# A change to a kernel

A Trainium2 kernel in raw Bass. Each change is traced through the code before it is run; then its result is given, and at the end why.

## The inputs

From the reference program:

~~~python
kernel_name = 'mk_seq_postln_d1_jaxref_r8_516b1a'
~~~

The reference program's inputs, by name, type and shape:

~~~text
L0_attn_X: float32 [8, 512, 128]
L0_attn_W_in: float32 [644, 128]
L0_attn_conv_w: float32 [384, 4]
L0_attn_conv_b: float32 [384]
L0_attn_dt_bias: float32 [4]
L0_attn_A_log: float32 [4]
L0_attn_D: float32 [4]
L0_attn_norm_w: float32 [256]
L0_attn_W_out: float32 [128, 256]
L0_ffn_w_qkv: float32 [128, 384]
L0_ffn_w_o: float32 [128, 128]
L0_ffn_g1: float32 [128]
L0_ffn_b1: float32 [128]
L0_ffn_wg: float32 [128, 8]
L0_ffn_w1: float32 [8, 128, 512]
L0_ffn_bb1: float32 [8, 512]
L0_ffn_w2: float32 [8, 512, 128]
L0_ffn_bb2: float32 [8, 128]
L0_ffn_g2: float32 [128]
L0_ffn_b2: float32 [128]
~~~

## The kernel

This version passes the check below. Parts that the changes do not touch are left out, as marked.

~~~python
import numpy as np
import concourse.bass as bass
from concourse import mybir
from contextlib import ExitStack
F32 = mybir.dt.float32
BF16 = mybir.dt.bfloat16
U32 = mybir.dt.uint32
ALU = mybir.AluOpType
ACT = mybir.ActivationFunctionType
AX = mybir.AxisListType
P = 128
BATCH, SEQ, D = 8, 512, 128
TILES = SEQ // P
EPS = 1e-5
DI, NS, MH, HD, TAPS = 256, 64, 4, 64, 4
# ... lines 16 to 18 left out
class Row:
    def __init__(self, it, p):
        self.it, self.p = it, p
    def __call__(self, per, k):
        return self.it * (2 * per) + (self.p * per + k)
# ... lines 24 to 39 left out
        self.row, self.n = row, 0
# ... lines 41 to 51 left out
def mamba_layer(nc, X, W_in, conv_w, conv_b, dt_bias, A_log, Dskip, norm_w, W_out, x1_dram):
    sems = []
    with ExitStack() as ctx:
        def sb(name, shape, dt=F32):
            return ctx.enter_context(nc.sbuf_tensor(name, shape, dt))
# ... lines 57 to 74 left out
        after = sb("after", [P, P])
# ... lines 76 to 114 left out
        ps = ctx.enter_context(nc.psum_tensor("psA", [P, 8, 512], F32))
        def bank(k, n=1):
            return ps[:, k:k + n, :].rearrange("p k n -> p (k n)")
# ... lines 118 to 365 left out
        def _(dve):
# ... lines 367 to 453 left out
            def states(row):
# ... lines 455 to 460 left out
                for c in range(1, TILES - 1):
# ... lines 462 to 466 left out
                    src = bank(2)[0:NS, DI:2 * DI] if c == 1 else bank(3)[0:NS, 0:DI]
                    nc.vector.tensor_tensor(hs[0:NS, c + 1, :], hs[0:NS, c + 1, :], src, ALU.add).then_inc(h_ready, 1)
# ... lines 469 to 701 left out
BASE = [0, E * REGION[0] + P]
# ... lines 703 to 711 left out
BIAS = D + FC
AH, DH = 16, 8
# ... lines 714 to 716 left out
GROUPS = AH // 4
VW = 32
def qkv_projection(nc, x1_dram, w_qkv, q_parts, k_parts, v_dram):
    sems = []
    with ExitStack() as ctx:
        def sb(name, shape, dt=F32):
            return ctx.enter_context(nc.sbuf_tensor(name, shape, dt))
# ... lines 724 to 737 left out
        ps = ctx.enter_context(nc.psum_tensor("psB0", [P, 8, 512], F32))
# ... lines 739 to 779 left out
        def _(act):
            def xT_copy(it, p):
# ... lines 782 to 785 left out
                nc.scalar.activation(xT[q][:, :], ps[:, 4 * q, :], ACT.Copy).then_inc(xT_sb, 1)
            def body(it, p, first, last):
# ... lines 788 to 791 left out
                for n, name in enumerate("qk"):
                    act.wait_ge(proj_ps, row(3, n + 1))
                    nc.scalar.activation(part[name][q][:, 0, :], ps[:, 4 * q + 1 + n, :], ACT.Copy,
                                         scale=SCALE[name]).then_inc(first_part, 1)
                act.wait_ge(proj_ps, row(3, 3))
                nc.scalar.activation(v[q][:, :, :].rearrange("p t n -> p (t n)"), ps[:, 4 * q + 3, :], ACT.Copy).then_inc(v_sb, 1)
# ... lines 798 to 803 left out
        def _(dve):
# ... lines 805 to 807 left out
            for it in range(0, BATCH // 2):
                for p in range(2):
                    row = Row(it, p)
                    dve.wait_ge(third_part, it * 4)
                    for n, name in enumerate("qk"):
                        dve.wait_ge(first_part, row(2, n + 1))
                        nc.vector.scalar_tensor_tensor(out=rest[name][p][:, :], in0=ps[:, 4 * p + 1 + n, :], scalar=SCALE[name],
# ... lines 815 to 820 left out
        def _(pe):
# ... lines 822 to 824 left out
            def turn(it, p):
# ... lines 826 to 829 left out
                for t in range(TILES):
                    ins = nc.tensor.transpose(ps[:, 4 * q, t * P:(t + 1) * P], x1[q][:, t, :], ident[:, :])
                ins.then_inc(xT_ps, 1)
            def body(it, p, first, last):
# ... lines 834 to 840 left out
                for n in range(2):
                    nc.tensor.matmul(ps[:, 4 * q + 1 + n, :], wqk[:, n, :, :].rearrange("p d h -> p (d h)"), xT[q][:, :],
                                     start=True, stop=True).then_inc(proj_ps, 1)
                for t in range(TILES):
                    ins = nc.tensor.matmul(ps[:, 4 * q + 3, t * P:(t + 1) * P], xT[q][:, t * P:(t + 1) * P],
# ... lines 846 to 850 left out
MAX_UNITS = [(qt, 4 * g + h, n) for g in range(GROUPS) for qt, n in ((0, 4), (1, 2), (2, 1), (3, 1)) for h in range(0, 4, n)]
EXP_UNITS = [(g, kt, h, n) for g in range(GROUPS) for kt, n in ((0, 1), (1, 1), (2, 2), (3, 4)) for h in range(0, 4, n)]
NMAX, NEXP, STEPS = len(MAX_UNITS), len(EXP_UNITS), GROUPS * TILES
EXP_COUNT = NEXP + 1
# ... lines 855 to 857 left out
PLACES = [("copy last pv", 0, 5), ("last heads", GROUPS - 1, 6), ("last divide", GROUPS - 1, 7), ("out", 0, 8), ("copy out", 0, 9),
          ("spread v", 0, 10), ("wo", 0, 10), ("residual", 0, 11), ("rstd", 0, 12), ("normalise", 0, 14), ("gain", 0, 15),
          ("copy pv", 0, 16), ("heads", 0, 17), ("divide", 0, 18), ("turn h", 0, 20), ("copy h", 0, 21), ("logits", 0, 22),
          ("copy pv", 1, 27), ("heads", 1, 28), ("divide", 1, 29), ("gate", 0, 31), ("ranks", 0, 32),
          ("max rows", 0, 38), ("copy pv", 2, 38), ("split max", 0, 39), ("heads", 2, 41), ("divide", 2, 42)]
# ... lines 863 to 871 left out
TAIL = {"copy last pv": 1, "last heads": 1, "last divide": 2, "out": 2, "copy out": 3, "wo": 3, "residual": 4, "rstd": 4, "normalise": 5,
# ... lines 873 to 881 left out
def schedule(b):
    out, done = [], 0
    last_unit = {g * TILES + kt: u for u, (g, kt, _, _) in enumerate(EXP_UNITS)}
    for slot in range(NEXP):
        out.append(("exp", slot))
        upto = min(NMAX, (slot + 1) * NMAX // MAX_DONE_AT)
        out += [("max", u) for u in range(done, upto)]
        done = upto
        out += [("last pv", s) for s, u in last_unit.items() if u + PV_LAG == slot + NEXP]
# ... lines 891 to 894 left out
        out += [("late scatter", i) for i, at in enumerate(SCATTER_AT) if at == slot + NEXP]
# ... lines 896 to 900 left out
    assert done == NMAX
    return out
def after():
    out = []
    for beat in range(AFTER_BEAT, max(NORM_AT) + 10):
# ... lines 906 to 908 left out
        out += [("late scatter", i) for i, k in enumerate(SCATTER_AT) if k == at + NEXP]
        if at == 0:
            out += [("last pv", g * TILES + kt) for u, (g, kt, h, n) in enumerate(EXP_UNITS) if h + n == 4 and u + PV_LAG >= NEXP]
        out += [(what, GROUPS - 1 if what in ("last heads", "last divide") else 0) for what, k in TAIL.items() if k == at]
# ... lines 913 to 922 left out
def exps_done(row, u):
    return row(EXP_COUNT, EXP_COUNT if u == NEXP - 1 else 0 if u == -1 else u + 1 if u >= 0 else u)
def repeated(ap, n):
    return bass.AP(tensor=ap.tensor, offset=ap.offset, ap=[[0, n]] + [list(x) for x in ap.ap])
def attention_and_experts(nc, x1_dram, q_parts, k_parts, v_dram, w_o, g1, b1, wg, w1, bb1, w2, bb2, g2, b2, slots, results, out):
    sems = []
    with ExitStack() as ctx:
        def sb(name, shape, dt=F32):
            return ctx.enter_context(nc.sbuf_tensor(name, shape, dt))
# ... lines 932 to 964 left out
        rstd = sb("rstd_c", [P, TILES])
        wgs = sb("wgs", [P, E])
        before16, ones16 = sb("before16", [P, P], BF16), sb("ones16", [P, P], BF16)
        rank = sb("rank", [P, E])
        count = pair("count", [P, E])
        rows_of = sb("rows_of", [P, TOPK, ALL_TILES])
        fill_at, fill_idx = pair("fill_at", [P, E]), pair("fill_idx", [P, E], U32)
        filler, nowhere = sb("filler", [P, PAY]), sb("nowhere", [P, 1])
        pay = [pair(f"pay{k}_", [P, TILES, PAY]) for k in range(TOPK)]
        hT = sb("hT_r", [P, SEQ])
        lg, lg2, key = sb("lg", [P, TILES, E]), sb("lg2", [P, TILES, E]), sb("key", [P, TILES, E])
        m = [sb(f"m{k}", [P, TILES, 1]) for k in range(TOPK)]
        kmax = sb("kmax", [P, TILES, 1])
        sel = sb("sel", [P, TOPK, TILES, E])
        cnt = sb("cnt", [P, TILES + 1, E], BF16)
        ex, den = sb("ex", [P, TILES]), sb("den_r", [P, TILES])
        pos = sb("pos", [P, TILES, E])
        pick = sb("pick", [P, TOPK, TILES, E])
        idx = pair("idx", [P, TOPK, TILES], U32)
        J, M = max(PART_TILES), [TILES * rows for rows in PART_ROWS]
        full, passed = [sb(f"full{g}", [1, E, M[g]]) for g in range(2)], sb("passed", [1, E, max(M)])
        table = sb("table", [1, 4, JOBS], U32)
        need, upto = sb("need", [1, E, 1]), sb("upto_p", [1, E + 1])
        number, ids = sb("number", [1, J]), sb("ids", [1, E])
        cmp = sb("cmp", [1, J, E])
        whose, begin, live, slot = sb("whose", [1, J, 1]), sb("begin", [1, J, 1]), sb("live", [1, J, 1]), sb("slot", [1, J, 1])
        h_all = sb("h_all", [P, ALL_TILES, D])
        w2s = sb("w2s", [P, E * F])
        biases = sb("biases", [P, E, BIAS])
        b2b, g2b = sb("b2b", [P, D]), sb("g2b", [P, D])
        hin = [sb(f"hin{k}", [P, PAY]) for k in range(RING)]
        y = [sb(f"y_e{k}", [P, D]) for k in range(RING)]
        hTe = pair("hT_e", [P, P])
        def over(at, end, *what):
            made = []
            for name, shape in what:
                made.append(nc.alloc_sbuf_tensor_at(name, shape, F32, offset=at))
                at += 4 * int(np.prod(shape[1:]))
            assert at <= end, (at, end)
            return made
        w1t = over(first_qk, first_qk + 8192, *[(f"w1t{k}", [P, F]) for k in range(4)])
        pre = over(first_qk + 8192, first_qk + 12288, *[(f"pre{k}", [P, FC, P]) for k in range(2)])
        gT = over(first_qk + 12288, first_qk + 16384, *[(f"gT{k}", [P, FC, P]) for k in range(2)])
        ys = over(first_qk + 16384, first_qk + 24576, *[(f"ys{k}", [P, TOPK, TILES, D]) for k in range(2)])
        x1r = over(first_qk + 24576, past_qk, *[(f"x1r{k}", [P, TILES, D]) for k in range(2)])
        s0, s1, n1, n2, rl, o = [over(second_qk + 4096 * k, first_qk, *[(f"{n}{q}_l", [P, TILES, D]) for q in range(2)])
                                 for k, n in enumerate(("s0", "s1", "n1", "n2", "r", "o"))]
# ... lines 1012 to 1018 stand in the diff
        def y_bank(j):
# ... lines 1020 to 1026 stand in the diff
        s_ps, mx_ready = sem("s_ps"), sem("mx_ready")
        mxT_ps, mpart_ready, mrows = sem("mxT_ps"), sem("mpart_ready"), [sem(f"mrows{p}") for p in range(2)]
        e_ps, exp_ready, masked, pv_ps = sem("e_ps"), sem("exp_ready"), sem("masked"), sem("pv_ps")
        oT_sb, oTt_ps, otok_ready = sem("oT_sb"), sem("oTt_ps"), sem("otok_ready")
        oT2_ps, oT2_sb, o_ps, x1r_loaded = sem("oT2_ps"), sem("oT2_sb"), sem("att_o_ps"), sem("x1r_loaded")
        r_ready, var_ready, rstd_ready, nrm_ready = sem("att_r"), sem("att_var"), sem("att_rstd"), sem("att_nrm")
        gain_done, h_ready = sem("gain_done"), sem("att_h_ready")
        wg_loaded, moe_loaded, route_consts = sem("wg_loaded"), sem("moe_loaded_early"), sem("route_constants")
        hT_ps, hT_sb, lg_ps, ids_ready = sem("hT_ps"), sem("hT_sb"), sem("lg_ps"), sem("ids_ready")
        chosen, gate_exp, pos_ps = sem("chosen"), sem("gate_exp"), sem("pos_ps")
        copied = [sem(f"copied{p}") for p in range(2)]
        scattered = [sem(f"scattered{b}") for b in range(BATCH)]
        planned, filled, dead_filled = [sem(f"planned{g}") for g in range(2)], [sem(f"filled{g}") for g in range(2)], sem("dead_filled")
        dve_own = sem("dve_own_c")
        biases_loaded = sem("moe_biases")
        h_loaded, stored = [sem(f"slots_loaded{k}") for k in range(RING)], [sem(f"results_stored{k}") for k in range(RING)]
        w1_loaded = [sem(f"w1_loaded{k}") for k in range(4)]
        ehT_ps, ehT_sb, up_ps, pre_ready, g_ready = sem("ehT_ps"), sem("ehT_sb"), sem("up_ps"), sem("pre_ready"), sem("g_ready")
        y_ps, y_ready, gated = sem("y_ps"), sem("ey_ready"), sem("gated")
        moe_in, x1_in, out_stored = [[sem(f"{n}{p}") for p in range(2)] for n in ("moe_loaded", "x1_in", "out_stored")]
        half_sum, sum_ready, x1_shifted = sem("moe_half_sum"), sem("moe_sum"), sem("x1_shifted")
        stats_ready, lvar_ready = [sem(f"lstats{k}") for k in range(2)], [sem(f"lvar_ready{k}") for k in range(2)]
        eps_added, lrstd_ready = [sem(f"leps{k}") for k in range(2)], [sem(f"lrstd_ready{k}") for k in range(2)]
        shift_ready = [sem(f"lshift{k}") for k in range(2)]
        n1_ready, gain_ready, lr_ready, o_ready = sem("ln1_ready"), sem("lgain_ready"), sem("lr_ready"), sem("o_ready")
        pool_passed, dve_passed, pe_passed = sem("pool_passed_c"), sem("dve_passed_c"), sem("pe_passed_c")
        block = ctx.enter_context(nc.Block())
        x1_rows = x1_dram.rearrange("b (t p) d -> b p t d", p=P)
        v_rows = v_dram.rearrange("b (t p) d -> b p t d", p=P)
        def wait(eng, sem, value):
            if value > 0:
                eng.wait_ge(sem, value)
        def offset(eng, row, j, bound):
            return eng.value_load(table[0:1, row, j:j + 1], min_val=0, max_val=bound)
        def part(b):
            return 0 if b < SPLIT else 1
        def times(it, p):
            return it + p // 2 + 1
        def row_tiles(it, p):
            return bass.ds(it * (2 * TILES) + p * TILES, TILES)
        QK_LOADS = 2 * PARTS * 16
        def load_group(sp, it, p, g):
            q, src, heads = p % 2, it * 2 + p, slice(4 * g, 4 * g + 4)
            for s in range(PARTS):
                at = s * PARTS * DH
                sp.dma_start(qx[q][at:at + PARTS * DH, heads, :],
                             q_parts[src].rearrange("j (d h) n -> (j d) h n", d=DH)[:, heads, :]).then_inc(qk_loaded[q][g], 16)
                k = k_parts[src, s].rearrange("(d h) n -> d h n", d=DH)[:, heads, :]
                sp.dma_start(kx[q][at:at + PARTS * DH, heads, :], repeated(k, PARTS)).then_inc(qk_loaded[q][g], 16)
        def load_v(sp, it, p):
            sp.dma_start(vtok[p % 2][:, :, :], v_rows[it * 2 + p]).then_inc(v_loaded[p % 2], 16)
        def store_max(sp, it, p):
            row, q = Row(it, p), p % 2
            sp.wait_ge(mpart_ready, row(4, 4))
            for s in range(PARTS):
                sp.dma_start(qx[q][QK_ROWS + s:QK_ROWS + s + 1, :, :].rearrange("p h (t n) -> p (h t) n", n=P),
                             mparts[:, s, :]).then_inc(mrows[q], 16)
        def copy_h(sp, it, p):
            q = p % 2
            sp.wait_ge(h_ready, Row(it, p)(1, 1))
            sp.dma_start(pay[0][q][:, :, 0:D], pay[1][q][:, :, 0:D]).then_inc(copied[q], 16)
            sp.dma_start(h_all[:, row_tiles(it, p), :], pay[1][q][:, :, 0:D]).then_inc(copied[q], 16)
        @block.sync
        def _(sp):
            for g in range(GROUPS):
                load_group(sp, 0, 0, g)
            load_v(sp, 0, 0)
            sp.dma_start(wo[:, :], w_o).then_inc(w_loaded, 16)
            sp.dma_start(g1b[:, :], over_partitions(g1)).then_inc(w_loaded, 16)
            sp.dma_start(b1b[:, :], over_partitions(b1)).then_inc(w_loaded, 16)
            sp.dma_start(wgs[:, :], wg).then_inc(wg_loaded, 16)
            sp.wait_ge(kones_made, 1)
            for q in range(2):
                sp.dma_start(kx[q][QK_ROWS:MAX_ROWS, :, :], kones[:, :].unsqueeze(1).broadcast_to([PARTS, AH, SEQ])).then_inc(kones_loaded, 16)
            for g in range(GROUPS):
                load_group(sp, 0, 1, g)
            load_v(sp, 0, 1)
            store_max(sp, 0, 0)
            def body(it, p, first, loads, last):
# ... lines 1106 to 1112 left out
                for g in range(GROUPS):
                    if g == GROUPS - 1 and not last:
                        store_max(sp, it, p + 1)
                    if loads:
                        sp.wait_ge(e_ps, row(NEXP, (g + 1) * NEXP // GROUPS))
# ... lines 1118 to 1160 left out
            def load_norm(b):
                q = b % 2
                if b in (0, SPLIT):
# ... lines 1164 to 1166 left out
                    if b == 0:
                        sp.wait_ge(e_ps, BATCH * NEXP)
# ... lines 1169 to 1177 left out
            sp.wait_ge(e_ps, (BATCH - 1) * NEXP)
# ... lines 1179 to 1199 left out
        def _(pool):
# ... lines 1201 to 1287 left out
                pool.wait_ge(eps_added[k], b + 1)
                nc.gpsimd.tensor_tensor(lrs[k][q][:, :], lrs[k][q][:, :], minus_half[:, :], ALU.pow).then_inc(lrstd_ready[k], 1)
            def gain2(b):
                q = b % 2
                if b >= 2:
                    wait_apart(pool, lr_ready, b - 1, pool_passed)
                pool.wait_ge(n1_ready, b + 1)
                nc.gpsimd.tensor_tensor(n2[q][:, :, :], n1[q][:, :, :], g2b[:, :].unsqueeze(1).broadcast_to([P, TILES, D]),
                                        ALU.mult).then_inc(gain_ready, 1)
            def body(it, p, first, last, items):
                row = Row(it, p)
                for what, n in items:
                    if what == "exp":
                        g, kt, h0, heads = EXP_UNITS[n]
                        if h0 + heads == 4:
                            step = g * TILES + kt
                            wait_apart(pool, exp_ready, exps_done(row, n), pool_passed)
                            nc.gpsimd.affine_select(out=pb[step % PBUF][:, :, 0:P], in_=pb[step % PBUF][:, :, 0:P],
                                                    compare_op=ALU.is_ge, fill=0.0, base=0,
                                                    pattern=[[0, 4], [1, P]], channel_multiplier=-1).then_inc(masked, 1)
                    elif what == "spread v" and not last:
                        if not first:
                            pool.wait_ge(pv_ps, row(STEPS, 0))
                        spread_v(pool, it, p + 1)
                    elif what == "rstd" and not first:
                        norm(it, p - 1)
                    elif what == "gain" and not first:
                        gain(it, p - 1)
                    elif what == "scatter" and not first:
                        scatter(it, p - 1, n)
                    elif what == "late scatter" and it * 2 + p >= 2:
                        scatter((it * 2 + p - 2) // 2, p % 2, n)
                    elif what == "fill":
                        fill(part(it * 2 + p - 1 if it * 2 + p == BATCH else 0), n)
                    elif what == "beat" and 0 <= n - 2 < JOBS:
                        store_result(n - 2)
                    elif what == "shift x1":
                        shift_x1(n)
                    elif what == "rstd 1":
                        last_rstd(n, 0)
                    elif what == "gain 2":
                        gain2(n)
                    elif what == "rstd 2":
                        last_rstd(n, 1)
            all_items(pool, body)
        @block.scalar
        def _(act):
            def exp_unit(row, u):
                g, kt, h0, heads = EXP_UNITS[u]
                step, width = g * TILES + kt, SEQ - kt * P
                src = ps[:, E_BANK + u % E_BANKS, 0:heads * width].rearrange("p (h n) -> p h n", n=width)
                act.wait_ge(e_ps, row(NEXP, u + 1))
                used = row(STEPS, step + 1 - PBUF)
                if not (isinstance(used, int) and used <= 0):
                    act.wait_ge(pv_ps, used)
                nc.scalar.activation(pb[step % PBUF][:, h0:h0 + heads, 0:width], src, ACT.Exp).then_inc(exp_ready, 2 if u == NEXP - 1 else 1)
            def oT_copy(row, g):
                act.wait_ge(pv_ps, row(STEPS, TILES * g + TILES))
                act.wait_ge(oTt_ps, row(GROUPS, g))
                nc.scalar.activation(oT[:, :], ps[:, PV_BANK, :], ACT.Copy).then_inc(oT_sb, 1)
            def oT2_copy(row):
                act.wait_ge(oT2_ps, row(1, 1))
                act.wait_ge(o_ps, row(1, 0))
                nc.scalar.activation(oT2[:, :], ps[:, MISC, :], ACT.Copy).then_inc(oT2_sb, 1)
            def hT_copy(it, p):
                row, q = Row(it, p), p % 2
                act.wait_ge(hT_ps, row(1, 1))
                act.wait_ge(lg_ps, row(1, 0))
                nc.scalar.activation(hT[:, :], ps[:, MISC, :], ACT.Copy).then_inc(hT_sb, 1)
                act.wait_ge(h_ready, row(1, 1))
                for k in range(TOPK):
                    nc.scalar.activation(pay[k][q][:, :, D:D + 1].bitcast(U32).rearrange("p t a -> p (t a)"), rows_of[:, k, row_tiles(it, p)],
                                         ACT.Copy).then_inc(ids_ready, 1)
            def gate(row):
                act.wait_ge(chosen, row(CHAIN, DIFFERENCE))
                nc.scalar.activation(ex[:, :], den[:, :], ACT.Exp).then_inc(gate_exp, 1)
            def turned(j):
                act.wait_ge(ehT_ps, j + 1)
                wait(act, up_ps, j - 1)
                nc.scalar.activation(hTe[j % 2][:, :], ps[:, ht_bank(j), 0:P], ACT.Copy).then_inc(ehT_sb, 1)
            def gelu(j):
                act.wait_ge(pre_ready, j + 1)
                wait(act, y_ps, j - 1)
                nc.scalar.activation(gT[j % 2][:, :, :], pre[j % 2][:, :, :], ACT.Gelu_apprx_tanh).then_inc(g_ready, 1)
            def gate_result(j):
                act.wait_ge(y_ready, j + 1)
                nc.scalar.activation(y[j % RING][:, :], y[j % RING][:, :], ACT.Copy, scale=hin[j % RING][:, D + 1:D + 2]).then_inc(gated, 1)
            def first_norm(b):
                q = b % 2
                act.wait_ge(shift_ready[0], b + 1)
                wait(act, gain_ready, b - 1)
                for t in range(TILES):
                    ins = nc.scalar.activation(n1[q][:, t, :], s1[q][:, t, :], ACT.Identity, bias=shift[0][q][:, t:t + 1],
                                               scale=lrs[0][q][:, t:t + 1])
                ins.then_inc(n1_ready, 1)
            def second_norm(b):
                q = b % 2
                act.wait_ge(shift_ready[1], b + 1)
                wait(act, out_stored[q], 16 * (b // 2))
                for t in range(TILES):
                    ins = nc.scalar.activation(o[q][:, t, :], rl[q][:, t, :], ACT.Identity, bias=shift[1][q][:, t:t + 1],
                                               scale=lrs[1][q][:, t:t + 1])
                ins.then_inc(o_ready, 1)
            act.wait_ge(route_consts, CONSTS)
            def body(it, p, first, last, items):
                row, before = Row(it, p), Row(it, p - 1)
                for what, n in items:
                    if what == "exp":
                        exp_unit(row, n)
                    elif what == "copy pv":
                        oT_copy(row, n)
                    elif what == "copy last pv" and not first:
                        oT_copy(before, GROUPS - 1)
                    elif what == "copy out" and not first:
                        oT2_copy(before)
                    elif what == "copy h" and not first:
                        hT_copy(it, p - 1)
                    elif what == "gate" and not first:
                        gate(before)
                    elif what == "beat":
                        if 0 <= n + 2 < JOBS:
                            turned(n + 2)
                        if 0 <= n + 1 < JOBS:
                            gelu(n + 1)
                        if 0 <= n - 1 < JOBS:
                            gate_result(n - 1)
                    elif what == "norm 1":
                        first_norm(n)
                    elif what == "norm 2":
                        second_norm(n)
            all_items(act, body)
        @block.vector
        def _(dve):
            nc.vector.memset(kones[:, :], 1.0).then_inc(kones_made, 1)
            for q in range(2):
                nc.vector.memset(vx[q][:, :, :, :], 0.0).then_inc(vx_made, 1)
            dve.wait_ge(vx_made, 2)
            for q in range(2):
                nc.vector.memset(vx[q][:, :, :, DH:DH + 1], 1.0).then_inc(vx_made, 1)
            def max_unit(row, u, banks=S_BANKS):
                qt, h0, heads = MAX_UNITS[u]
                width = (qt + 1) * P
                dve.wait_ge(s_ps, row(NMAX, u + 1))
                nc.vector.tensor_reduce(mx[:, h0:h0 + heads, qt],
                                        ps[:, S_BANK + u % banks, 0:heads * width].rearrange("p (h n) -> p h n", n=width),
                                        AX.X, ALU.max).then_inc(mx_ready, 1)
            def max_rows(row, it, p):
                q = p % 2
                src = ps[0:TILES * AH, MISC, 0:P]
                dve.wait_ge(mxT_ps, row(1, 1))
                if not (isinstance(it, int) and times(it, p - 1) <= 0):
                    dve.wait_ge(mrows[1 - q], times(it, p - 1) * 16 * PARTS)
                nc.vector.tensor_scalar(mparts[:, 0, :], src, -1.0, None, ALU.mult).then_inc(mpart_ready, 1)
                dve.wait_ge(mpart_ready, row(4, 1))
                nc.vector.scalar_tensor_tensor(out=mrest[:, :], in0=src, scalar=-1.0, in1=mparts[:, 0, :],
                                               op0=ALU.mult, op1=ALU.subtract).then_inc(mpart_ready, 1)
                dve.wait_ge(mpart_ready, row(4, 2))
                nc.vector.tensor_copy(mparts[:, 1, :], mrest[:, :]).then_inc(mpart_ready, 1)
                dve.wait_ge(mpart_ready, row(4, 3))
                nc.vector.tensor_tensor(mparts[:, 2, :], mrest[:, :], mparts[:, 1, :], ALU.subtract).then_inc(mpart_ready, 1)
            def heads(row, g):
                src = ps[:, MISC, :].rearrange("p (t r n) -> p t r n", t=TILES, r=4)
                dve.wait_ge(oTt_ps, row(GROUPS, g + 1))
                dve.wait_ge(otok_ready, row(2 * GROUPS, 2 * g))
                nc.vector.reciprocal(rc[:, :, :, :], src[:, :, :, DH:DH + 1]).then_inc(otok_ready, 1)
                dve.wait_ge(otok_ready, row(2 * GROUPS, 2 * g + 1))
                if g == 0:
                    dve.wait_ge(oT2_ps, row(1, 0))
                nc.vector.tensor_tensor(otok[:, :, g * 32:(g + 1) * 32].rearrange("p t (r d) -> p t r d", r=4),
                                        src[:, :, :, 0:DH], rc[:, :, :, :].broadcast_to([P, TILES, 4, DH]),
                                        ALU.mult).then_inc(otok_ready, 1)
            def residual(row):
                dve.wait_ge(o_ps, row(1, 1))
                dve.wait_ge(x1r_loaded, row(16, 16))
                nc.vector.tensor_tensor(r[:, :, :].rearrange("p t n -> p (t n)"), ps[:, MISC, :],
                                        r[:, :, :].rearrange("p t n -> p (t n)"), ALU.add).then_inc(r_ready, 1)
                dve.wait_ge(r_ready, row(1, 1))
                for t in range(TILES):
                    ins = nc.vector.bn_stats(bst[:, t, :], r[:, t, :])
                ins.then_inc(dve_own, 1)
                dve.wait_ge(rstd_ready, row(2, 0))
                wait_apart(dve, dve_own, row(1, 1), dve_passed)
                for t in range(TILES):
                    ins = nc.vector.bn_aggr(mv[:, t, :], bst[:, t, :])
                ins.then_inc(var_ready, 1)
            def normalise(row):
                dve.wait_ge(var_ready, row(1, 1))
                dve.wait_ge(rstd_ready, row(2, 2))
                for t in range(TILES):
                    ins = nc.vector.tensor_scalar(r[:, t, :], r[:, t, :], mv[:, t, 0:1], rstd[:, t:t + 1],
                                                  ALU.subtract, ALU.mult)
                ins.then_inc(nrm_ready, 1)
            def choose(it, p, i):
                row, q = Row(it, p), p % 2
                v = nc.vector
# ... lines 1483 to 1485 left out
                if i == 0:
                    dve.wait_ge(lg_ps, row(1, 1))
                    ins = v.tensor_copy(lg[:, :, :].rearrange("p t e -> p (t e)"), ps[:, MISC, 0:TILES * E])
# ... lines 1489 to 1509 left out
                elif i == 14:
                    dve.wait_ge(pos_ps, row(1, 1))
                    ins = v.tensor_tensor(pos[:, :, :], ps[:, MISC, 0:TILES * E].rearrange("p (t e) -> p t e", e=E),
                                          by_tile(count[part(it * 2 + p)][:, :].unsqueeze(1)), ALU.add)
                elif i == 15:
                    ends = count[part(it * 2 + p)]
                    ins = v.tensor_tensor(ends[:, :], ps[:, MISC, TILES * E:(TILES + 1) * E], ends[:, :], ALU.add)
# ... lines 1517 to 1534 left out
            def plan(g, i):
# ... lines 1536 to 1577 left out
                else:
                    row, src, number_, op = {21: (0, slot, BASE[g], ALU.add), 23: (1, whose, BIAS, ALU.mult),
                                             24: (2, whose, F, ALU.mult), 25: (3, whose, P, ALU.mult)}[i]
                    ins = v.tensor_scalar(table[:, row, FIRST_TILE[g]:FIRST_TILE[g] + n], src[:, 0:n, 0], float(number_), None, op)
# ... lines 1582 to 1588 left out
            def bias(j):
# ... lines 1590 to 1594 left out
                nc.vector.tensor_tensor(pre[j % 2][:, :, :], ps[:, UP_BANK + j % 2, :].rearrange("p (c n) -> p c n", c=FC),
                                        flat[:, bass.ds(at + D, FC)].unsqueeze(2).broadcast_to([P, FC, P]),
                                        ALU.add).then_inc(pre_ready, 1)
            def result(j):
# ... lines 1599 to 1601 left out
                nc.vector.tensor_tensor(y[j % RING][:, :], ps[:, y_bank(j), 0:D], flat[:, bass.ds(at, D)],
# ... lines 1603 to 1639 left out
            for u in range(NMAX):
                max_unit(Row(0, 0), u, FIRST_BANKS)
            max_rows(Row(0, 0), 0, 0)
            def body(it, p, first, last, items):
                row, before, after = Row(it, p), Row(it, p - 1), Row(it, p + 1)
                for what, n in items:
                    if what == "max" and not last:
                        max_unit(after, n)
                    elif what == "split max" and not last:
                        max_rows(after, it, p + 1)
                    elif what == "divide":
                        heads(row, n)
                    elif what == "last divide" and not first:
                        heads(before, n)
                    elif what == "residual" and not first:
                        residual(before)
                    elif what == "normalise" and not first:
                        normalise(before)
                    elif what == "choose" and not first:
                        choose(it, p - 1, n)
                    elif what == "plan":
                        plan(1 if it * 2 + p == BATCH else 0, n)
                    elif what == "beat":
                        if 0 <= n + 1 < JOBS:
                            bias(n + 1)
                        if 0 <= n < JOBS:
                            result(n)
                        if 0 <= n + 2 < JOBS:
                            find_bias(n + 2)
                    elif what == "sum 1":
                        moe_sum(n)
                    elif what == "sum 2":
                        moe_sum2(n)
                    elif what == "moments 1":
                        moments1(n)
                    elif what == "shift 1":
                        norm_shift(n, 0)
                    elif what == "residual 2":
                        last_residual(n)
                    elif what == "moments 2":
                        moments2(n)
                    elif what == "shift 2":
                        norm_shift(n, 1)
            dve.wait_ge(route_consts, CONSTS)
            all_items(dve, body)
        @block.tensor
        def _(pe):
            pe.wait_ge(consts, 6)
            def max_unit(row, it, p, u, banks=S_BANKS):
                qt, h0, heads = MAX_UNITS[u]
                q, width = p % 2, (qt + 1) * P
                if u % (NMAX // GROUPS) == 0:
                    pe.wait_ge(qk_loaded[q][h0 // 4], times(it, p) * QK_LOADS)
                n = row(NMAX, u + 1 - banks)
                if not isinstance(n, int) or n > 0:
                    pe.wait_ge(mx_ready, n)
                for j in range(heads):
                    out = ps[:, S_BANK + u % banks, j * width:(j + 1) * width]
                    nc.tensor.matmul(out, qx[q][0:QK_ROWS, h0 + j, qt * P:(qt + 1) * P],
                                     kx[q][0:QK_ROWS, h0 + j, 0:width], start=True, stop=False)
                    ins = nc.tensor.matmul(out[:, qt * P:width], ident16[:, :], hide[:, :], start=False, stop=True)
                ins.then_inc(s_ps, 1)
            def max_rows(row):
                wait_apart(pe, mx_ready, row(NMAX, NMAX), pe_passed)
                nc.tensor.transpose(ps[0:TILES * AH, MISC, 0:P], mx[:, :, :].rearrange("p h t -> p (h t)"),
                                    ident[:, :]).then_inc(mxT_ps, 1)
            def exp_unit(row, it, p, u):
                g, kt, h0, heads = EXP_UNITS[u]
                q, width = p % 2, SEQ - kt * P
                if u == 0:
                    pe.wait_ge(mrows[q], times(it, p) * 16 * PARTS)
                free = exps_done(row, u - E_BANKS)
                if not isinstance(free, int) or free > 0:
                    pe.wait_ge(exp_ready, free)
                for j in range(heads):
                    ins = nc.tensor.matmul(ps[:, E_BANK + u % E_BANKS, j * width:(j + 1) * width],
                                           kx[q][0:MAX_ROWS, 4 * g + h0 + j, kt * P:(kt + 1) * P],
                                           qx[q][0:MAX_ROWS, 4 * g + h0 + j, kt * P:SEQ], start=True, stop=True)
                ins.then_inc(e_ps, 1)
            def pv(row, it, p, step):
                g, kt = divmod(step, TILES)
                q, width = p % 2, SEQ - kt * P
                if step == 0:
                    pe.wait_ge(vx_ready, row(1, 1))
                if kt == 0:
                    pe.wait_ge(oT_sb, row(GROUPS, g))
                pe.wait_ge(masked, row(STEPS, step + 1))
                for j in range(4):
                    ins = nc.tensor.matmul(ps[32 * j:32 * (j + 1), PV_BANK, kt * P:SEQ], vx[q][:, kt, 4 * g + j, :],
                                           pb[step % PBUF][:, j, 0:width], start=(kt == 0), stop=(kt == TILES - 1))
                ins.then_inc(pv_ps, 1)
            def heads(row, g):
                pe.wait_ge(oT_sb, row(GROUPS, g + 1))
                pe.wait_ge(otok_ready, row(2 * GROUPS, 2 * g))
                for t in range(TILES):
                    ins = nc.tensor.transpose(ps[:, MISC, t * P:(t + 1) * P], oT[:, t * P:(t + 1) * P], ident[:, :])
                ins.then_inc(oTt_ps, 1)
            def out_proj(row):
                pe.wait_ge(otok_ready, row(2 * GROUPS, 2 * GROUPS))
                for t in range(TILES):
                    ins = nc.tensor.transpose(ps[:, MISC, t * P:(t + 1) * P], otok[:, t, :], ident[:, :])
                ins.then_inc(oT2_ps, 1)
            def out_proj2(row):
                pe.wait_ge(oT2_sb, row(1, 1))
                for t in range(TILES):
                    ins = nc.tensor.matmul(ps[:, MISC, t * P:(t + 1) * P], oT2[:, t * P:(t + 1) * P], wo[:, :],
                                           start=True, stop=True)
                ins.then_inc(o_ps, 1)
            def turn_h(it, p):
                pe.wait_ge(h_ready, Row(it, p)(1, 1))
                for t in range(TILES):
                    ins = nc.tensor.transpose(ps[:, MISC, t * P:(t + 1) * P], pay[1][p % 2][:, t, 0:D], ident[:, :])
                ins.then_inc(hT_ps, 1)
            def logits(row):
                pe.wait_ge(hT_sb, row(1, 1))
                for t in range(TILES):
                    ins = nc.tensor.matmul(ps[:, MISC, t * E:(t + 1) * E], hT[:, t * P:(t + 1) * P], wgs[:, :],
                                           start=True, stop=True)
                ins.then_inc(lg_ps, 1)
            def ranks(row):
                pe.wait_ge(chosen, row(CHAIN, COUNTED))
                nc.tensor.matmul(ps[:, MISC, 0:(TILES + 1) * E], before16[:, :], cnt[:, :, :].rearrange("p t e -> p (t e)"),
                                 start=True, stop=False)
                for t in range(TILES):
                    later = TILES - t
                    ins = nc.tensor.matmul(ps[:, MISC, (t + 1) * E:(TILES + 1) * E].rearrange("p (t e) -> p t e", e=E), ones16[:, :],
                                           cnt[:, t, :].unsqueeze(1).broadcast_to([P, later, E]), start=False, stop=(t == TILES - 1))
                ins.then_inc(pos_ps, 1)
            for u in range(NMAX):
                max_unit(Row(0, 0), 0, 0, u, FIRST_BANKS)
            max_rows(Row(0, 0))
            pe.wait_ge(w_loaded, 48)
            pe.wait_ge(kones_loaded, 32)
            pe.wait_ge(vx_made, 4)
            pe.wait_ge(wg_loaded, 16)
            pe.wait_ge(route_consts, CONSTS)
            def turn(j):
                pe.wait_ge(h_loaded[j % RING], (j // RING + 1) * 16)
                if j >= EARLY_TILES:
                    pe.wait_ge(exp_ready, exps_done(Row(BATCH // 2 - 1, 1), NEXP - 1))
                wait(pe, ehT_sb, since(j, ht_bank))
                nc.tensor.transpose(ps[:, ht_bank(j), 0:P], hin[j % RING][:, 0:D], ident[:, :]).then_inc(ehT_ps, 1)
            def up(j):
                pe.wait_ge(ehT_sb, j + 1)
                pe.wait_ge(w1_loaded[j % 4], (j // 4 + 1) * 16)
                wait(pe, pre_ready, j - 1)
                for c in range(FC):
                    ins = nc.tensor.matmul(ps[:, UP_BANK + j % 2, c * P:(c + 1) * P], w1t[j % 4][:, c * P:(c + 1) * P],
                                           hTe[j % 2][:, :], start=True, stop=True)
                ins.then_inc(up_ps, 1)
            at_w2 = {}
            def find_w2(j):
                if j in FIRST_TILE:
                    pe.wait_ge(planned[FIRST_TILE.index(j)], PLAN)
                at_w2[j] = offset(pe, 2, j, (E - 1) * F)
# ... lines 1795 to 1800 stand in the diff
                for c in range(FC):
                    ins = nc.tensor.matmul(ps[:, y_bank(j), 0:D], gT[j % 2][:, c, :], w2s[:, bass.ds(at + c * D, D)],
                                           start=(c == 0), stop=(c == FC - 1))
                ins.then_inc(y_ps, 1)
            def body(it, p, first, last, items):
                row, before, after = Row(it, p), Row(it, p - 1), Row(it, p + 1)
                for what, n in items:
                    if what == "beat":
                        if 0 <= n < JOBS:
                            down(n)
                        if 0 <= n + 2 < JOBS:
                            up(n + 2)
                        if 0 <= n + 1 < JOBS:
                            find_w2(n + 1)
                        if 0 <= n + 3 < JOBS:
                            turn(n + 3)
                    elif what == "exp":
                        exp_unit(row, it, p, n)
                    elif what == "max" and not last:
                        max_unit(after, it, p + 1, n)
                    elif what == "max rows" and not last:
                        pe.wait_ge(otok_ready, row(2 * GROUPS, 2 * 2))
                        if not first:
                            pe.wait_ge(chosen, before(CHAIN, MOVED))
                        max_rows(after)
                    elif what == "pv":
                        pv(row, it, p, n)
                    elif what == "last pv" and not first:
                        pv(before, it, p - 1, n)
                    elif what == "heads":
                        if n == 0:
                            if not first:
                                pe.wait_ge(r_ready, before(1, 1))
                        elif n == 1 and not first:
                            pe.wait_ge(chosen, before(CHAIN, LOGITS_READ))
                        elif n == 2 and not last:
                            pe.wait_ge(mpart_ready, after(4, 2))
                        elif n == 2:
                            pe.wait_ge(chosen, before(CHAIN, MOVED))
                        heads(row, n)
                    elif what == "last heads" and not first:
                        heads(before, n)
                    elif what == "out" and not first:
                        out_proj(before)
                    elif what == "wo" and not first:
                        out_proj2(before)
                    elif what == "turn h" and not first:
                        if it * 2 + p < BATCH:
# ... lines 1849 to 1888 left out
~~~

## The check

Each version is built for the chip and then run in the instruction-level simulator with its race detector on. The run must end, and the outputs must be finite and agree with the reference within bounds. A version can fail by a data race, a semaphore race, a deadlock, NaN or inf, wrong values, a read of memory that it has not written, or a refusal by the build. The simulator fills memory that was never written with NaN and refuses most reads of bytes that still belong to an earlier tile.

## Change 1, to the kernel above

~~~diff
--- before.py
+++ after.py
@@ -1012,7 +1012,7 @@
         lbst, lmv, lrs, shift = [[pair(f"{n}{k}_l", sh) for k in range(2)]
                                  for n, sh in (("bst", [P, TILES, 6]), ("mv", [P, TILES, 2]), ("rs", [P, TILES]), ("shift", [P, TILES]))]
         ps = ctx.enter_context(nc.psum_tensor("psB", [P, 8, 512], F32))
-        S_BANK, E_BANK, PV_BANK, MISC = 0, 4, 6, 7
+        S_BANK, E_BANK, PV_BANK, MISC = 0, 3, 6, 7
         UP_BANK = 1
         def ht_bank(j):
             return 5 if j % 2 and j >= EARLY_TILES else 0
@@ -1020,7 +1020,7 @@
             return 4 if j % 2 and j >= EARLY_TILES else 3
         def since(j, bank):
             return max([0] + [i + 1 for i in range(j) if bank(i) == bank(j)])
-        S_BANKS, E_BANKS, FIRST_BANKS = 4, 2, 6
+        S_BANKS, E_BANKS, FIRST_BANKS = 3, 3, 6
         w_loaded, consts, vx_made = sem("wo_loaded"), sem("att_constants"), sem("vx_made")
         kones_made, kones_loaded = sem("kones_made"), sem("kones_loaded")
         qk_loaded, v_loaded, vx_ready = [[sem(f"qk_loaded{p}_{g}") for g in range(GROUPS)] for p in range(2)], [sem(f"v_loaded{p}") for p in range(2)], sem("vx_ready")
@@ -1795,6 +1795,7 @@
             def down(j):
                 if j == 0:
                     pe.wait_ge(moe_loaded, E * 16)
+                    pe.wait_ge(exp_ready, exps_done(Row(BATCH // 2 - 1, 1), NEXP - 1))
                 at = at_w2[j]
                 pe.wait_ge(g_ready, j + 1)
                 wait(pe, y_ready, since(j, y_bank))
~~~

### Trace

1. The hunks, in order.
 - Hunk 1: `E_BANK` 4 becomes 3. `S_BANK` 0, `PV_BANK` 6 and `MISC` 7 stay.
 - Hunk 2: `S_BANKS` 4 becomes 3 and `E_BANKS` 2 becomes 3. `FIRST_BANKS` stays 6. Scores now rotate over banks 0-2 and exps over banks 3-5.
 - Hunk 3: `down(0)` on PE gains a wait on `exp_ready` for all exps of the last image.

2. Unit counts. `MAX_UNITS` has 1+2+4+4 = 11 per group, so NMAX = 44. `EXP_UNITS` has 4+4+2+1 = 11 per group, so NEXP = 44 and EXP_COUNT = 45. The last exp increments by 2, which accounts for 45. The old bank counts 4 and 2 both divide 44. Three does not: 44 % 3 = 2. Does any wait assume that the rotation carries over between images?

3. Scores, first image. Units use `u % 6`, banks 0-5. `max_rows(Row(0,0))` on PE waits for `mx_ready` at `row(NMAX, NMAX)` = 44, so every DVE read is finished before exps write banks 3-5 or image 1's scores write 0-2. This closes.

4. Scores, later images. Image 2, u=0 writes bank 0 and waits `row(44, 1-3)`, which is 42 of the preceding image's reads. That image's unit 42 also sits in bank 0 (42 % 3 = 0) and needs count 43. Taken alone the wait is one short. PE, however, issues `max_rows(after)` in the preceding body, with `wait_apart(pe, mx_ready, row(NMAX, NMAX), ...)`, before the next set of scores. The full 44 is therefore required, and the score side holds.

5. Exps inside one image. u=3 writes bank 3 and waits `exps_done(row, 0)` = 1, so unit 0 was read. u=20 is bank 5 and waits for unit 17, also bank 5. u=43 is bank 4 and waits for unit 40, bank 4. All correct.

6. Exps across images, image 0 to image 1. Old image: unit 41 in bank 5, unit 42 in bank 3, unit 43 in bank 4. New u=0 writes bank 3 with `free = exps_done(row, -3)` = 45-3 = 42, which proves units 0..41. The bank's last reader is unit 42, needing 43. New u=1 writes bank 4 with free = 45-2 = 43, while unit 43 needs 45. New u=2 writes bank 5 with free = 45, more than needed. With two banks, u=0 waited for unit 42 in the same bank; now the pairing is shifted.

7. Is something else on PE ordering new u=0 behind ACT's exp 42? `mrows[q]` follows `mpart_ready`, which comes from scores and not from exps. The wait on e_ps for loads is PE's own count. `heads` 2 at slot 41 needs `oT_sb` of group 2, whose units end at 32. A `pv` of step 14 would wait `masked`, hence exp 42, and it stands at slot 42+PV_LAG. `schedule` appends `("exp", slot)` first in each slot, so any PV_LAG of 2 or more puts it after new exp 0.

8. PV_LAG itself is on a left-out line. The placements bound it: "copy pv" 0 at 16 after unit 10, 1 at 27 after unit 21, 2 at 38 after unit 32, and "copy last pv" at 5 after unit 43, each a gap of 6. They fit a lag near 5 or 6 and do not suggest 1. With such a lag neither step 14 nor 15 is waited for before new exps 0 and 1.

9. The accesses then meet: PE writes `ps[:, E_BANK + 0, ...]`, all 128 partitions of bank 3, once exp 41 is done, which is when ACT begins `nc.scalar.activation` of unit 42 out of bank 3. The Trainium skill says that two engines on one bank and quadrant at once raise a PSUM collision, and that guarding is by bank and quadrant (by bank is the simple version), not by address. The overlap is also on the same bytes, so exp 42 could take the new image's scores.

10. Expert banks. `y_bank` gives 3 for early tiles, now an exp bank, and the added wait protects `down(0)`. Does that wait stall PE? If the beat holding `down(0)` is inside the last image's schedule, before its exp matmuls, PE waits for exps it has not issued, a deadlock. `range(AFTER_BEAT, ...)` and EARLY_TILES hint at beats in that body, but their values and slots are left out. It would occur in image 7. `ht_bank` 0/5 and the banks 1-2 for `up` keep clear of live exps: `turn` waits for the exps from EARLY_TILES on.

11. Weighing. The exp rotation fault is met at the first image change, well before any stall at `down(0)`. It depends only on the lag exceeding 1, which the placements support. The forecast is an unordered PE write against an ACT read in PSUM bank 3, reported as a data race.

Verdict before the run: it fails with a data race (chance of passing: 5 in 100).

### Result

The version failed with a data race.

~~~text
PsumBankConflict: PSUM bank conflict (core 0): PE WRITE(psB) and the earlier Activation READ(psB) both use PSUM bank 3, partitions 0-31, and nothing orders them: the earlier instruction is Activation instruction #263 and engine PE is only synchronized with Activation instructions through #262.
Prior Instruction I-7479 : ACT Activation wait:S[pv_ps]>=11 out=[dt.float32@pb2_set+1024:[[2048, 128], [512, 2], [1, 256]]] in=[dt.float32@psB_set+1536:[[4096, 128], [1, 512]], 0, 1, 0] func=ActivationFunctionType.Exp  update:S[exp_ready]++1
Current Instruction I-13670 :  PE Matmult wait:S[exp_ready]>=42 out=[dt.float32@psB_set+1536:[[4096, 128], [1, 512]]] in=[dt.bfloat16@qx1_set:[[8192, 75], [1, 512]], dt.bfloat16@kx1_set:[[8192, 75], [1, 128]]] start_tensor_calc=True stop_tensor_calc=True tile_size=(128, 128) tile_position=(0, 0)  update:S[e_ps]++1
~~~

## Trying a fix

Step 6 found it: PE's `exp_ready` wait for 42 covers Activation #262, while #263 is unit 42, still reading bank 3. The wait must follow the bank across 44 % 3. Step 10's stall at `down(0)` is likely, so early y tiles share bank 0 instead, with waits both ways.

~~~diff
--- before.py
+++ after.py
@@ -1018,5 +1018,5 @@
             return 5 if j % 2 and j >= EARLY_TILES else 0
         def y_bank(j):
-            return 4 if j % 2 and j >= EARLY_TILES else 3
+            return 0 if j < EARLY_TILES else 3 + j % 2
         def since(j, bank):
             return max([0] + [i + 1 for i in range(j) if bank(i) == bank(j)])
@@ -1709,5 +1709,5 @@
                 if u == 0:
                     pe.wait_ge(mrows[q], times(it, p) * 16 * PARTS)
-                free = exps_done(row, u - E_BANKS)
+                free = exps_done(row, u - E_BANKS if u >= E_BANKS else -1 - (NEXP - 1 - u) % E_BANKS)
                 if not isinstance(free, int) or free > 0:
                     pe.wait_ge(exp_ready, free)
@@ -1779,4 +1779,5 @@
                     pe.wait_ge(exp_ready, exps_done(Row(BATCH // 2 - 1, 1), NEXP - 1))
                 wait(pe, ehT_sb, since(j, ht_bank))
+                wait(pe, y_ready, max([0] + [i + 1 for i in range(j - 2) if y_bank(i) == ht_bank(j)]))
                 nc.tensor.transpose(ps[:, ht_bank(j), 0:P], hin[j % RING][:, 0:D], ident[:, :]).then_inc(ehT_ps, 1)
             def up(j):
@@ -1796,8 +1797,8 @@
                 if j == 0:
                     pe.wait_ge(moe_loaded, E * 16)
-                    pe.wait_ge(exp_ready, exps_done(Row(BATCH // 2 - 1, 1), NEXP - 1))
                 at = at_w2[j]
                 pe.wait_ge(g_ready, j + 1)
                 wait(pe, y_ready, since(j, y_bank))
+                wait(pe, ehT_sb, max([0] + [i + 1 for i in range(min(j + 3, JOBS)) if ht_bank(i) == y_bank(j)]))
                 for c in range(FC):
                     ins = nc.tensor.matmul(ps[:, y_bank(j), 0:D], gT[j % 2][:, c, :], w2s[:, bass.ds(at + c * D, D)],
~~~

New units 0, 1 and 2 now wait for 43, 45 and 42 of the preceding image's count, matching units 42, 43 and 41. Early `down(j)` waits for the turned copy j + 2, and `turn(j)` waits for result j - 3, so bank 0 has one user at a time. Both awaited items need only PE work issued earlier in the beat order. The risk is a left-out item order that these tighter waits turn into a deadlock, or a left-out use of a bank number. Chance of passing: 79 in 100.

The patched version passed the check.

The run confirms the patched version in the simulator (it was not run on a chip). The exp wait is cured exactly. That `down(0)` would stall was a guess at left-out lines; the bank 0 hunks drop the added wait and give up overlap between turned tiles and early results. The forecast's "waits for the turned copy j + 2" holds only where that tile uses bank 0. "Result j - 3" holds only where turned tile j and result j - 3 both use bank 0; a later tile turned in bank 0 waits for the last early result. No other printed place needs mending.

## Why change 1 failed

The deciding rule, from the message and the Trainium skill's PSUM page, is that two engines on one bank and quadrant must be ordered. A wait that looks back by the rotation depth names the bank's last reader across images only if the bank index carries on or the depth divides the units per image; otherwise another wait must cover that reader, and none did here. Before the change it restarted too, but 2 divides 44, so bank and wait named the same unit. On a chip an overlap gives `PSUM_COLLISION` and wrong reads, and the bytes are also overwritten (not run).

The trace in hindsight. The forecast was right, and step 6 decided it. Step 7 holds for the printed lines. Step 8 rested on a left-out `PV_LAG`, inferred from the placements; the message's "only synchronized with Activation instructions through #262" confirms that no such wait came first. Step 10's possible stall at `down(0)` leaned on unseen `AFTER_BEAT` and `EARLY_TILES`. The failing run stopped at the race, and the patched version took that wait out. Step 4's closure for scores across images was not tested by the first message, but the patched version keeps three score banks with unchanged waits and passed, which agrees with it.

To carry over. When a rotation depth changes, check whether it divides the units per outer iteration. If it does not, and the index restarts each iteration while the wait counts back across it, recompute for the first units which reader of that bank the wait proves, and where it falls short look for another wait that covers that reader, as `max_rows` does for the scores.
